# Embedding lookup, two-level field interactions and a three-layer top network

A Trainium2 kernel in raw Bass, and a series of changes to it. Each change is traced through the code, then its result is given.

The kernel takes 512 samples in four groups of 128. The GpSimd queue gathers embedding rows by indirect DMA; in groups 1 to 3, four fields are instead looked up by one-hot matmuls, and the vector engine masks and reduces the result. The vector engine transposes the embeddings into the PSUM banks `sg_a` and `sg_b` and builds `l` (squares, products, single fields), while `R` holds the fields in blocks for `t_block`, which multiplies the two on the tensor engine. The scalar engine copies the products out to `t_in` and `t_ac`, which feed `z` and then the top layers in `h1p` and `h2y` (the last group uses other banks too). Three ring banks are handed out in the order of the list `turns`, `bank_free` names the semaphore count that releases each one, and explicit semaphores order the other work between engines.

## The inputs

The reference program's inputs, by name, type and shape:

~~~text
dense_ctx: float32 [512, 16]
ids: int32 [512, 26]
tbl_0: float32 [12500, 32]
tbl_1: float32 [1250, 32]
tbl_2: float32 [1250, 32]
tbl_3: float32 [1000, 32]
tbl_4: float32 [12500, 32]
tbl_5: float32 [1000, 32]
tbl_6: float32 [1250, 32]
tbl_7: float32 [1250, 32]
tbl_8: float32 [1000, 32]
tbl_9: float32 [12500, 32]
tbl_10: float32 [1000, 32]
tbl_11: float32 [12500, 32]
tbl_12: float32 [125000, 32]
tbl_13: float32 [1000, 32]
tbl_14: float32 [12500, 32]
tbl_15: float32 [125000, 32]
tbl_16: float32 [12500, 32]
tbl_17: float32 [1000, 32]
tbl_18: float32 [1000, 32]
tbl_19: float32 [125000, 32]
tbl_20: float32 [125000, 32]
tbl_21: float32 [12500, 32]
tbl_22: float32 [1000, 32]
tbl_23: float32 [125000, 32]
tbl_24: float32 [125000, 32]
tbl_25: float32 [12500, 32]
W_top1: float32 [272, 512]
b_top1: float32 [512]
W_top2: float32 [512, 256]
b_top2: float32 [256]
W_top3: float32 [256, 1]
L0_rec_W1: float32 [128, 26, 26]
L0_rec_b1: float32 [128]
L0_rec_W2: float32 [128, 128, 26]
L0_rec_b2: float32 [128]
~~~

## The kernel

This version passes the check below.

~~~python
from contextlib import ExitStack
import concourse.bass as bass
from concourse import mybir
from concourse.alu_op_type import AluOpType as ALU
F32 = mybir.dt.float32
BF16 = mybir.dt.bfloat16
I32 = mybir.dt.int32
ACT = mybir.ActivationFunctionType
AX = mybir.AxisListType
P = 128
NF = 26
NH = NF // 2
K = 32
B = 512
G = B // P
NT = P // 4
PARTS = ((0, NH), (NH, NF - 2), (NF - 2, NF))
Q1 = (NH + 1) // 2
Q2 = NH - Q1
NIN = NH + Q1 * (Q1 - 1) // 2 + Q2 * (Q2 - 1) // 2
SGL = NIN
ONE = SGL + NH
HALF = 64
ACR = HALF
NX = Q1 * Q2
MC = ACR + NX
assert ONE + 2 == HALF
BLK = 4
NB = NT // BLK
XBLK = 8
TB = NB + NT // XBLK
LW = 2 * (HALF + NX)
L3_AT = 1
OH_AT = (4, 6)
WARM_CTX, WARM_VA = 9, 7
RING = 3
MIX = NX + NH * NH
PR = NIN + NX + NIN + 1
PR_ACROSS, PR_OWN, PR_ONE = NIN, NIN + NX, PR - 1
GR = NH * NF + NH * NH
GCH = (127, 128, 126, 126)
GC = len(GCH)
GOFF = tuple(sum(GCH[:i]) for i in range(GC))
assert sum(GCH) == GR and GOFF[2] <= NH * NF and GCH[2] == GCH[3]
H = 128
CTX = 16
SLOTS = P // CTX
CTX_SLOTS = ("hi", "mid", "lo", None, "hi", "mid", "hi", None)
D1, D2 = 512, 256
OH = (3, 5, 8, 10)
OH_G = 1
OCT = 8
OR = 1000 // OCT
M1, M2 = D1 // P, D2 // P
def inner_pairs():
    at, out = NH, []
    for q_first, q_end in ((0, Q1), (Q1, NH)):
        for p in range(q_first, q_end - 1):
            n = q_end - 1 - p
            out.append((at, p, p + 1, n))
            at += n
    assert at == NIN
    return out
def build(nc, a, y):
    with ExitStack() as ctx:
        def sb(name, shape, dt=F32):
            return ctx.enter_context(nc.sbuf_tensor(name, shape, dt))
        def sem(name):
            return ctx.enter_context(nc.semaphore(name))
        idx = sb("idx", [P, G, NF], I32)
        emb = sb("emb", [P, G, NF * K])
        l = sb("l", [P, NT, LW])
        R = sb("r", [P, NT, 4, NF])
        t_in = sb("t_in", [P, NF, P])
        t_ac = sb("t_ac", [P, NH, P])
        gram = sb("gram", [P, GC, P])
        ident = sb("ident", [P, P])
        w1 = sb("w1", [P, NF, NF])
        w2_room = sb("w2_room", [P, NF * PR])
        prod = w2_room[:, :].rearrange("p (j w) -> p j w", w=PR)
        w2t = sb("w2t", [P, NF, H])
        w1s = sb("w1s", [P, 2 * PR + MIX + NX])
        w1p = [w1s[:, 0:PR], w1s[:, PR + MIX + NX:]]
        w1x = [w1s[:, PR:PR + NX], w1s[:, PR + MIX:PR + MIX + NX]]
        w1ab = w1s[:, PR + NX:PR + MIX].rearrange("p (u v) -> p u v", v=NH)
        w1_of = [w1s[:, 0:PR + MIX], w1s[:, PR + NX:]]
        w1g = sb("w1g", [P, GR])
        mix = sb("mix", [P, NF, MIX])
        vh_in = sb("vh_in", [P, NF, P])
        vh_ac = sb("vh_ac", [P, NH, MC])
        v_in = sb("v_in", [P, NF, H])
        v_ac = sb("v_ac", [P, NH, H])
        wg = sb("wg", [P, GC, H])
        rows = sb("rows", [10, P])
        cols = sb("cols", [P, 10])
        kb = sb("kb", [P, 2])
        ctx_in = sb("ctx_in", [P, G, CTX])
        ctx_part = sb("ctx_part", [P, G, CTX], BF16)
        ctx_rest = [sb(f"ctx_rest{i}", [P, G, CTX]) for i in range(2)]
        ctx_x = sb("ctx_x", [P, G, SLOTS, CTX])
        ctx_t = sb("ctx_t", [P, G, P], BF16)
        wt1 = sb("wt1", [P, 2, D1])
        wt1c_in = sb("wt1c_in", [P, D1])
        wt1c_mid = sb("wt1c_mid", [P, D1], BF16)
        wt1c_rest = [sb("wt1c_rest", [P, D1]), wt1c_in]
        wt1c = sb("wt1c", [P, D1], BF16)
        wt2 = sb("wt2", [P, M1, D2])
        z = sb("z", [P, 2, P])
        h1 = sb("h1", [P, M1, P])
        h2 = sb("h2", [P, M2, P])
        yrow = sb("yrow", [1, B])
        octet = sb("octet", [P, len(OH), B - OH_G * P], I32)
        onehot = octet[:, :, :].bitcast(F32)
        small_tbl = sb("small_tbl", [P, len(OH), OCT * K])
        place_in = sb("place_in", [P, G - OH_G, len(OH)], I32)
        place = sb("place", [P, G - OH_G, len(OH)])
        mask = sb("mask", [P, G - OH_G, len(OH), OCT])
        iota_p = sb("iota_p", [P, 1], I32)
        iota_pf = sb("iota_pf", [P, 1])
        iota_a = sb("iota_a", [P, OCT], I32)
        iota_af = sb("iota_af", [P, OCT])
        masked = ctx_x[:, :, :, :].rearrange("p g s c -> p (g s c)").rearrange("p (f a d) -> p f a d", f=2, a=OCT)
        gram_dram = nc.dram_tensor("gram_scratch", [GR, P], F32, kind="Internal").ap()
        ring = [ctx.enter_context(nc.psum_tensor(f"ring{i}", [P, 512], F32)) for i in range(RING)]
        sg = [ctx.enter_context(nc.psum_tensor(f"sg_{x}", [P, 512], F32)) for x in "ab"]
        sgt = [bank[:, 0:NT * NH].rearrange("p (t f) -> p t f", f=NH) for bank in sg]
        zp = [None, ctx.enter_context(nc.psum_tensor("z2p", [P, 512], F32))[:, 0:P]]
        h1p = ctx.enter_context(nc.psum_tensor("h1p", [P, M1, P], F32))
        h2y = ctx.enter_context(nc.psum_tensor("h2y", [P, 4, P], F32))
        h2p, yp = [h2y[:, m, :] for m in range(M2)], h2y[0:1, M2, :]
        h2_tail, y_tail = [h1p[:, 0, :], h2p[1]], zp[1][0:1, :]
        ids_in = sem("ids_in")
        w2_in = sem("w2_in")
        w1_in = sem("w1_in")
        rows_in = sem("rows_in")
        ctx_loaded = sem("ctx_loaded")
        wt_in = sem("wt_in")
        wt1c_loaded = sem("wt1c_loaded")
        gathered = [[sem(f"gathered{g}_{c}") for c in range(3)] for g in range(G)]
        part_in = sem("part_in")
        ident_step = sem("ident_step")
        ctx_split = sem("ctx_split")
        wt1c_split = sem("wt1c_split")
        pre_done = sem("pre_done")
        pre_out = sem("pre_out")
        w1_ready = sem("w1_ready")
        vh_mixed = sem("vh_mixed")
        vh_ready = sem("vh_ready")
        zeroed = sem("zeroed")
        gap_zeroed = sem("gap_zeroed")
        singles = sem("singles")
        singles_out = sem("singles_out")
        r_ready = sem("r_ready")
        pairs = sem("pairs")
        t_done = sem("t_done")
        t_out = sem("t_out")
        gram_a_stored = sem("gram_a_stored")
        gram_b_stored = sem("gram_b_stored")
        gram_in = sem("gram_in")
        z2_done = sem("z2_done")
        z1_done = sem("z1_done")
        z1_ready = sem("z1_ready")
        z2_ready = sem("z2_ready")
        h1_done = sem("h1_done")
        h1_ready = sem("h1_ready")
        h2_done = sem("h2_done")
        h2_ready = sem("h2_ready")
        y_done = sem("y_done")
        y_ready = sem("y_ready")
        y_out = sem("y_out")
        octet_in = sem("octet_in")
        place_loaded = sem("place_loaded")
        small_in = sem("small_in")
        iota_ready = sem("iota_ready")
        octet_step = sem("octet_step")
        onehot_ready = sem("onehot_ready")
        picked = sem("picked")
        masked_ready = sem("masked_ready")
        picked_out = sem("picked_out")
        kb_ready = sem("kb_ready")
        def cut(count, most):
            return [(j, min(most, count - j)) for j in range(0, count, most)]
        pre = [("ctx", 0, 0), ("small", 0, 0)]
        pre += [("mix", x, 1) for x in range(NF)]
        pre += [("wg", 0, 0)]
        EARLY = len(pre)
        pre += [("v_ac", j, n) for j, n in cut(NH, 4)]
        LATE = len(pre)
        pre += [("v_in", j, n) for j, n in cut(NH, 4)]
        LATER = len(pre)
        pre += [("v_in", NH + j, n) for j, n in cut(NH, 4)]
        at = {b: n for n, b in enumerate(pre)}
        turns = [("pre", n) for n in range(EARLY)] + [("t", n) for n in range(TB)]
        def picks(g):
            return [("oh", (g - OH_G) * 2 + k) for k in range(2)] if OH_G <= g < G else []
        turns += [("pre", n) for n in range(EARLY, LATE)]
        turns += [("pre", n) for n in range(LATE, len(pre))] + [("z1", 0)]
        for g in range(1, G):
            for n in range(TB):
                turns += [("t", TB * g + n)]
                if n in OH_AT and picks(g + 1):
                    turns += [picks(g + 1)[OH_AT.index(n)]]
            turns += [("z1", g)]
        turn_of = {t: i for i, t in enumerate(turns)}
        def bank_of(kind, n):
            return ring[turn_of[kind, n] % RING]
        def bank_free(kind, n):
            i = turn_of[kind, n] - RING
            if i < 0:
                return None
            old, m = turns[i]
            return {"pre": pre_out, "t": t_out, "z1": z1_ready, "oh": picked_out}[old], m + 1
        def pick_bank(g, n):
            return [h1p, h2y][n][:, :, :].rearrange("p m b -> p (m b)") if g == 1 else bank_of("oh", n)[:, :]
        h1_tail = [bank[:, 0:P] for bank in ring if bank is not bank_of("z1", G - 1)] + [bank[:, 0:P] for bank in sg]
        MIX_OUT = [at[("mix", NH - 1, 1)] + 1, at[("mix", NF - 1, 1)] + 1]
        def rows_of(g, f0, f1):
            return sum(not (g >= OH_G and f in OH) for f in range(f0, f1))
        def lc(c, col, n):
            o = c * HALF + col if col < HALF else 2 * HALF + c * NX + col - HALF
            return l[:, :, o:o + n]
        def vcol(c, js, col, n):
            if col < HALF:
                return vh_in[:, js, c * HALF + col:c * HALF + col + n]
            return vh_ac[:, js, c * HALF + col - HALF:c * HALF + col - HALF + n]
        block = ctx.enter_context(nc.Block())
        @block.sync
        def _(sp):
            sp.dma_start(idx[:, :, :], a["ids"].rearrange("(g p) f -> p g f", p=P)).then_inc(ids_in, 16)
            sp.dma_start(w2t[:, :, :], a["L0_rec_W2"]).then_inc(w2_in, 16)
            sp.dma_start(w1[:, :, :], a["L0_rec_W1"]).then_inc(w1_in, 16)
            sp.dma_start(wt1[:, :, :], a["W_top1"][0:2 * P, :].rearrange("(c p) n -> p c n", p=P)).then_inc(wt_in, 16)
            for s in range(SLOTS):
                sp.dma_start(wt1c_in[s * CTX:(s + 1) * CTX, :], a["W_top1"][2 * P:2 * P + CTX, :]).then_inc(wt1c_loaded, 16)
            sp.dma_start(wt2[:, :, :], a["W_top2"].rearrange("(c p) n -> p c n", p=P)).then_inc(wt_in, 16)
            sp.dma_start(octet[0:OR, :, :], a["octet_ids"]).then_inc(octet_in, 16)
            sp.dma_start(place_in[:, :, :], a["place_ids"]).then_inc(place_loaded, 16)
            for i, f in enumerate(OH):
                sp.dma_start(small_tbl[0:OR, i, :], a[f"tbl_{f}"].rearrange("(r a) d -> r (a d)", a=OCT)).then_inc(small_in, 16)
            for g in range(G):
                for c, (f0, f1) in enumerate(PARTS):
                    sp.wait_ge(gathered[g][c], 16 * rows_of(g, f0, f1))
                    sp.sem_inc(part_in, 1)
            sp.wait_ge(y_ready, G)
            sp.dma_start(y.rearrange("b o -> o b"), yrow[:, :]).then_inc(y_out, 16)
            sp.wait_ge(y_out, 16)
        @block.gpsimd
        def _(pool):
            pool.memset(ident[:, :], 0.0).then_inc(ident_step, 1)
            pool.wait_ge(ident_step, 1)
            pool.affine_select(out=ident[:, :], in_=ident[:, :], compare_op=ALU.not_equal, fill=1.0, base=0,
                               pattern=[[-1, P]], channel_multiplier=1).then_inc(ident_step, 1)
            pool.iota(iota_p[:, :], pattern=[[0, 1]], base=0, channel_multiplier=1).then_inc(iota_ready, 1)
            pool.iota(iota_a[:, :], pattern=[[1, OCT]], base=0, channel_multiplier=0).then_inc(iota_ready, 1)
            pool.wait_ge(ids_in, 16)
            for g in range(G):
                for f in range(NF):
                    if g >= OH_G and f in OH:
                        continue
                    part = [c for c, (f0, f1) in enumerate(PARTS) if f0 <= f < f1][0]
                    pool.indirect_dma_start(
                        out=emb[:, g, f * K:(f + 1) * K], out_offset=None, in_=a[f"tbl_{f}"][:, :],
                        in_offset=bass.IndirectOffsetOnAxis(ap=idx[:, g, f:f + 1], axis=0),
                    ).then_inc(gathered[g][part], 16)
        @block.vector
        def _(dve):
            dve.memset(ctx_x[:, :, :, :], 0.0).then_inc(ctx_split, 1)
            for c in range(2):
                dve.memset(lc(c, ONE, 1), 1.0)
                dve.memset(lc(c, ONE + 1, 1), 0.0)
                dve.memset(vh_in[:, c * NH:(c + 1) * NH, c * HALF:(c + 1) * HALF], 0.0)
                dve.memset(vh_in[:, (1 - c) * NH:(2 - c) * NH, c * HALF + SGL:(c + 1) * HALF], 0.0)
            dve.memset(vh_ac[:, :, NX:HALF], 0.0)
            dve.memset(t_ac[P // 4:HALF, :, :], 0.0).then_inc(gap_zeroed, 1)
            dve.wait_ge(ctx_loaded, 16)
            x = ctx_in
            for n, part in enumerate(("hi", "mid", "lo")):
                dve.tensor_copy(ctx_part[:, :, :], x[:, :, :]).then_inc(ctx_split, 1)
                dve.wait_ge(ctx_split, 2 * n + 2)
                for s in range(SLOTS):
                    if CTX_SLOTS[s] == part:
                        last = dve.tensor_copy(ctx_x[:, :, s, :], ctx_part[:, :, :])
                if n < 2:
                    last = dve.tensor_tensor(ctx_rest[n][:, :, :], x[:, :, :], ctx_part[:, :, :], ALU.subtract)
                    x = ctx_rest[n]
                last.then_inc(ctx_split, 1)
                dve.wait_ge(ctx_split, 2 * n + 3)
            dve.memset(R[:, 0:NT // 2, :, :], 0.0)
            dve.wait_ge(w1_in, 16)
            dve.tensor_tensor(w1ab, w1[:, 0:NH, NH:NF], w1[:, NH:NF, 0:NH].rearrange("p v u -> p u v"), ALU.add)
            for c in range(2):
                o = c * NH
                last = dve.tensor_tensor(w1x[c].rearrange("p (u v) -> p u v", v=Q2), w1[:, o:o + Q1, o + Q1:o + NH],
                                         w1[:, o + Q1:o + NH, o:o + Q1].rearrange("p v u -> p u v"), ALU.add)
            last.then_inc(w1_ready, 1)
            dve.wait_ge(w1_ready, 1)
            w1flat = w1[:, :, :].rearrange("p u v -> p (u v)")
            for c in range(2):
                o = c * NH
                d0 = o * (NF + 1)
                pairs_of = w1p[1 - c]
                dve.tensor_copy(pairs_of[:, 0:NH], w1flat[:, d0:d0 + (NH - 1) * (NF + 1) + 1:NF + 1])
                for col, p, q, n in inner_pairs():
                    dve.tensor_tensor(pairs_of[:, col:col + n], w1[:, o + p, o + q:o + q + n],
                                      w1[:, o + q:o + q + n, o + p], ALU.add)
                last = dve.tensor_copy(pairs_of[:, PR_ACROSS:PR_OWN], w1x[c])
            last.then_inc(w1_ready, 1)
            dve.wait_ge(w1_ready, 2)
            for d in range(2):
                last = dve.tensor_copy(w1p[d][:, PR_OWN:PR_ONE], w1p[1 - d][:, 0:NIN])
            last.then_inc(w1_ready, 1)
            wga = w1g[:, 0:NH * NF].rearrange("p (u v) -> p u v", v=NF)
            dve.tensor_copy(wga[:, :, 0:NH], w1[:, 0:NH, 0:NH])
            dve.tensor_copy(wga[:, :, NH:NF], w1ab)
            dve.tensor_copy(w1g[:, NH * NF:GR].rearrange("p (u v) -> p u v", v=NH), w1[:, NH:NF, NH:NF]).then_inc(w1_ready, 1)
            def mixed(c, x0, x1, quarters):
                first, n = (0, NH * NH) if not quarters else (NH * NH, NX)
                if c == 0:
                    first = NX - first if not quarters else 0
                v = mix[:, c * NH + x0:c * NH + x1, first:first + n]
                return v.rearrange("p x (u v) -> p x u v", v=NH if not quarters else Q2)
            def mixed_terms(c):
                dve.wait_ge(pre_out, MIX_OUT[c])
                def m(x, xn, u, un):
                    v = mixed(c, x, x + xn, False)
                    return v[:, :, u:u + un, :] if c == 0 else v[:, :, :, u:u + un].rearrange("p x j u -> p x u j")
                def sums(dst, x, xn, u, un):
                    return dve.tensor_tensor(dst, m(x, xn, u, un), m(u, un, x, xn).rearrange("p q x j -> p x q j"), ALU.add)
                js = slice((1 - c) * NH, (2 - c) * NH)
                for p in range(NH):
                    dve.tensor_copy(vcol(c, js, p, 1).rearrange("p j o -> p (j o)"), m(p, 1, p, 1).rearrange("p a b j -> p (a b j)"))
                for col, p, q, n in inner_pairs():
                    sums(vcol(c, js, col, n).rearrange("p j (x q) -> p x q j", x=1), p, 1, q, n)
                for p in range(Q1):
                    last = sums(vcol(c, slice(0, NH), ACR + p * Q2, Q2).rearrange("p j (x q) -> p x q j", x=1), p, 1, Q1, Q2)
                last.then_inc(vh_mixed, 1)
            def add_unmixed(c):
                dve.wait_ge(pre_out, MIX_OUT[1])
                dve.wait_ge(vh_mixed, c + 1)
                js, w = slice((1 - c) * NH, (2 - c) * NH), prod[:, (1 - c) * NH:(2 - c) * NH, :]
                v, x = vcol(c, js, 0, NIN), vcol(c, slice(0, NH), ACR, NX)
                if c == 0:
                    dve.tensor_copy(vcol(c, js, ONE, 1), w[:, :, PR_ONE:PR])
                dve.tensor_tensor(v, v, w[:, :, 0:NIN], ALU.add)
                dve.tensor_tensor(x, x, w[:, :, PR_ACROSS:PR_OWN], ALU.add).then_inc(vh_ready, 1)
            def own_terms(c):
                for quarter, (x0, x1) in enumerate(((0, Q1), (Q1, NH))):
                    js = slice(c * NH + Q1, c * NH + NH) if quarter == 0 else slice(c * NH, c * NH + Q1)
                    def m(x, xn, u, un):
                        v = mixed(c, x, x + xn, True)
                        u -= x0
                        return v[:, :, u:u + un, :] if quarter == 0 else v[:, :, :, u:u + un].rearrange("p x j u -> p x u j")
                    for p in range(x0, x1):
                        dve.tensor_copy(vcol(c, js, p, 1).rearrange("p j o -> p (j o)"), m(p, 1, p, 1).rearrange("p a b j -> p (a b j)"))
                    for col, p, q, n in inner_pairs():
                        if x0 <= p < x1:
                            last = dve.tensor_tensor(
                                vcol(c, js, col, n).rearrange("p j (x q) -> p x q j", x=1),
                                m(p, 1, q, n), m(q, n, p, 1).rearrange("p q x j -> p x q j"), ALU.add)
                last.then_inc(vh_mixed, 1)
                dve.wait_ge(vh_mixed, 3 + c)
                js, w = slice(c * NH, (c + 1) * NH), prod[:, c * NH:(c + 1) * NH, :]
                v = vcol(c, js, 0, NIN)
                if c == 0:
                    dve.tensor_copy(vcol(c, js, ONE, 1), w[:, :, PR_ONE:PR])
                dve.tensor_tensor(v, v, w[:, :, PR_OWN:PR_ONE], ALU.add).then_inc(vh_ready, 1)
            def one_hot():
                dve.wait_ge(iota_ready, 2)
                dve.wait_ge(octet_in, 16)
                dve.tensor_copy(iota_pf[:, :], iota_p[:, :])
                dve.tensor_copy(iota_af[:, :], iota_a[:, :])
                dve.tensor_scalar(octet[0:OR, :, :], octet[0:OR, :, :], 3, None, ALU.logical_shift_right).then_inc(octet_step, 1)
                dve.wait_ge(place_loaded, 16)
                dve.tensor_scalar(place_in[:, :, :], place_in[:, :, :], OCT - 1, None, ALU.bitwise_and).then_inc(octet_step, 1)
                dve.wait_ge(octet_step, 2)
                dve.tensor_scalar(onehot[0:OR, :, :], octet[0:OR, :, :], iota_pf[0:OR, 0:1], None, ALU.is_equal).then_inc(onehot_ready, 1)
                dve.tensor_copy(place[:, :, :], place_in[:, :, :]).then_inc(octet_step, 1)
                dve.wait_ge(octet_step, 3)
                n = (G - OH_G) * len(OH)
                dve.tensor_tensor(mask[:, :, :, :].rearrange("p g f a -> p (g f) a"),
                                  place[:, :, :].rearrange("p g f -> p (g f)").unsqueeze(2).to_broadcast([P, n, OCT]),
                                  iota_af[:, :].unsqueeze(1).to_broadcast([P, n, OCT]), ALU.is_equal).then_inc(octet_step, 1)
                dve.wait_ge(octet_step, 4)
            def pick(g):
                for kind, n in picks(g):
                    k = n % 2
                    dve.wait_ge(picked, n + 1)
                    src = pick_bank(g, n).rearrange("p (f a d) -> p f a d", f=2, a=OCT)
                    pair = mask[:, g - OH_G, 2 * k:2 * k + 2, :].unsqueeze(3).to_broadcast([P, 2, OCT, K])
                    if n > 0:
                        dve.wait_ge(picked_out, n)
                    dve.tensor_tensor(masked, src, pair, ALU.mult).then_inc(masked_ready, 1)
                    dve.wait_ge(masked_ready, n + 1)
                    f0, f1 = OH[2 * k], OH[2 * k + 1]
                    dst = emb[:, g, :].rearrange("p (f d) -> p f d", d=K)[:, f0:f1 + 1:f1 - f0, :]
                    dve.tensor_reduce(dst, masked.rearrange("p f a d -> p f d a"), AX.X, ALU.add).then_inc(picked_out, 1)
            def take_part(g, part):
                f0, f1 = PARTS[part]
                c = f0 // NH
                o = f0 - c * NH
                w = f1 - f0
                dve.wait_ge(part_in, 3 * g + part + 1)
                if part == 0 and picks(g):
                    dve.wait_ge(picked_out, picks(g)[-1][1] + 1)
                dve.transpose(sgt[c][:, :, o:o + w].rearrange("p t f -> p f t"),
                              emb[:, g, f0 * K:f1 * K]).then_inc(singles, 1)
                if g > 0 and part == 0:
                    dve.wait_ge(t_done, TB * (g - 1) + NB)
                dve.wait_ge(singles, 3 * g + part + 1)
                dve.tensor_copy(lc(c, SGL + o, w), sgt[c][:, :, o:o + w]).then_inc(singles_out, 1)
            def fill_r(g, part):
                if g == 0:
                    return
                f0, f1 = PARTS[part]
                c = f0 // NH
                o, w = f0 - c * NH, f1 - f0
                if part == 0:
                    dve.wait_ge(t_done, TB * g)
                for q in range(4):
                    s = slice(K * q, K * (q + 1))
                    last = dve.tensor_copy(R[s, :, q, f0:f1], sgt[c][s, :, o:o + w])
                last.then_inc(r_ready, 1)
            def squares(c):
                return dve.tensor_tensor(lc(c, 0, NH), sgt[c], lc(c, SGL, NH), ALU.mult)
            def products(c, runs):
                for col, p, q, n in runs:
                    last = dve.tensor_tensor(lc(c, col, n), sgt[c][:, :, q:q + n],
                                             lc(c, SGL + p, 1).to_broadcast([P, NT, n]), ALU.mult)
                return last
            inner = inner_pairs()
            across = [(ACR + p * Q2, p, Q1, Q2) for p in range(Q1)]
            def build_a(g):
                take_part(g, 0)
                dve.wait_ge(singles_out, 3 * g + 1)
                squares(0)
                products(0, inner).then_inc(pairs, 1)
                fill_r(g, 0)
                products(0, across).then_inc(pairs, 1)
            def build_b(g):
                take_part(g, 1)
                fill_r(g, 1)
                take_part(g, 2)
                dve.wait_ge(singles_out, 3 * g + 3)
                squares(1)
                products(1, inner).then_inc(pairs, 1)
                fill_r(g, 2)
                products(1, across).then_inc(pairs, 1)
            def split_wt1c():
                mid, lo = slice(P // 2, 3 * P // 4), slice(3 * P // 4, P)
                low = slice(P // 2, P)
                dve.wait_ge(wt1c_loaded, 16 * SLOTS)
                dve.tensor_copy(wt1c[:, :], wt1c_in[:, :]).then_inc(wt1c_split, 1)
                dve.wait_ge(wt1c_split, 1)
                dve.tensor_tensor(wt1c_rest[0][low, :], wt1c_in[low, :], wt1c[low, :], ALU.subtract).then_inc(wt1c_split, 1)
                dve.wait_ge(wt1c_split, 2)
                dve.tensor_copy(wt1c[mid, :], wt1c_rest[0][mid, :])
                dve.tensor_copy(wt1c_mid[lo, :], wt1c_rest[0][lo, :]).then_inc(wt1c_split, 1)
                dve.wait_ge(wt1c_split, 3)
                dve.tensor_tensor(wt1c_rest[1][lo, :], wt1c_rest[0][lo, :], wt1c_mid[lo, :], ALU.subtract).then_inc(wt1c_split, 1)
                dve.wait_ge(wt1c_split, 4)
                dve.tensor_copy(wt1c[lo, :], wt1c_rest[1][lo, :]).then_inc(wt1c_split, 1)
            dve.memset(R[:, NT // 2:NT, :, :], 0.0).then_inc(zeroed, 1)
            split_wt1c()
            one_hot()
            build_a(0)
            mixed_terms(0)
            add_unmixed(0)
            build_b(0)
            mixed_terms(1)
            add_unmixed(1)
            own_terms(0)
            own_terms(1)
            pick(1)
            for g in range(1, G):
                build_a(g)
                build_b(g)
                pick(g + 1)
        @block.tensor
        def _(pe):
            def keep_warm(count):
                for _ in range(count):
                    pe.matmul(h1p[:, 0, :], ident[:, :], ident[:, :], start=True, stop=True)
            def prepare(n):
                kind, c, m = pre[n]
                ps = bank_of("pre", n)
                if bank_free("pre", n):
                    pe.wait_ge(*bank_free("pre", n))
                if kind == "small":
                    pe.wait_ge(rows_in, 16 * 5)
                    last = pe.transpose(ps[:, 0:10], rows[:, :], ident[0:10, 0:10])
                elif kind == "ctx":
                    keep_warm(WARM_CTX)
                    pe.wait_ge(ctx_split, 7)
                    for g in range(G):
                        last = pe.transpose(ps[:, g * P:(g + 1) * P], ctx_x[:, g, :, :].rearrange("p s c -> p (s c)"), ident[:, :])
                elif kind == "mix":
                    if c == 0:
                        pe.wait_ge(w1_ready, 3)
                        pe.wait_ge(pre_out, at[("small", 0, 0)] + 1)
                        pe.wait_ge(w2_in, 16)
                    last = pe.matmul(ps[:, 0:PR + MIX], w2t[:, c, :], w1_of[c // NH], start=True, stop=True)
                elif kind == "wg":
                    pe.wait_ge(w1_ready, 4)
                    for i in range(GC):
                        w = GCH[i]
                        last = pe.transpose(ps[0:w, i * H:(i + 1) * H], w1g[:, GOFF[i]:GOFF[i] + w], ident[:, :])
                else:
                    if kind == "v_ac":
                        pe.wait_ge(vh_ready, 2)
                    else:
                        pe.wait_ge(vh_ready, 3 if c < NH else 4)
                    v = {"v_ac": vh_ac, "v_in": vh_in}[kind]
                    for i in range(m):
                        last = pe.transpose(ps[0:v.shape[2], i * H:(i + 1) * H], v[:, c + i, :], ident[:, :])
                last.then_inc(pre_done, 1)
            def t_block(g, n, first):
                if n == 0:
                    pe.wait_ge(pairs, 4 * g + 3)
                    pe.wait_ge(r_ready, 3 * (g + 1))
                elif n == NB:
                    pe.wait_ge(pairs, 4 * (g + 1))
                pe.wait_ge(*bank_free("t", TB * g + n))
                ps = bank_of("t", TB * g + n)
                if n < NB:
                    for i in range(BLK):
                        t = n * BLK + i
                        fields = R[:, t, :, :].rearrange("p q f -> p (q f)")
                        s = slice(i * 4 * NF, (i + 1) * 4 * NF)
                        pe.matmul(ps[0:HALF, s], l[:, t, 0:HALF], fields, start=True, stop=True)
                        last = pe.matmul(ps[HALF:P, s], l[:, t, HALF:P], fields, start=True, stop=True)
                else:
                    for i in range(XBLK):
                        t = (n - NB) * XBLK + i
                        s = slice(i * 4 * NH, (i + 1) * 4 * NH)
                        pe.matmul(ps[0:NX, s], l[:, t, P:P + NX], R[:, t, :, NH:NF], start=True, stop=True)
                        last = pe.matmul(ps[HALF:HALF + NX, s], l[:, t, P + NX:LW], R[:, t, :, 0:NH], start=True, stop=True)
                last.then_inc(t_done, 1)
            def look_up(g, ks=(0, 1)):
                for kind, n in [p for p in picks(g) if p[1] % 2 in ks]:
                    if n == 0:
                        pe.wait_ge(onehot_ready, 1)
                        pe.wait_ge(small_in, 16 * len(OH))
                    if g > 1:
                        pe.wait_ge(*bank_free("oh", n))
                    ps = pick_bank(g, n)
                    for i in range(2):
                        f = 2 * (n % 2) + i
                        last = pe.matmul(ps[:, i * OCT * K:(i + 1) * OCT * K], onehot[0:OR, f, (g - OH_G) * P:(g - OH_G + 1) * P],
                                         small_tbl[0:OR, f, :], start=True, stop=True)
                    last.then_inc(picked, 1)
            def gram_part(g):
                pe.wait_ge(gram_in, 48 * (g + 1))
                pe.wait_ge(*bank_free("z1", g))
                for i in range(GC):
                    w = GCH[i]
                    last = pe.matmul(bank_of("z1", g)[:, 0:P], wg[0:w, i, :], gram[0:w, i, :], start=(i == 0), stop=(i == GC - 1))
                last.then_inc(z1_done, 1)
            def z_group(g, first, tail=False):
                def inner(j0, j1, start=False, stop=False):
                    for j in range(j0, j1):
                        last = pe.matmul(zp[1], v_in[:, j, :], t_in[:, j, :], start=(start and j == j0), stop=(stop and j == j1 - 1))
                    return last
                def across(start=False, stop=False):
                    for j in range(NH):
                        last = pe.matmul(zp[1], v_ac[0:MC, j, :], t_ac[0:MC, j, :], start=(start and j == 0), stop=(stop and j == NH - 1))
                    return last
                if first:
                    pe.wait_ge(t_out, TB * (g + 1))
                    pe.wait_ge(pre_out, LATE)
                    across(start=True)
                    for n in range(LATE, LATER):
                        prepare(n)
                    pe.wait_ge(pre_out, LATER)
                    inner(0, NH)
                    for n in range(LATER, len(pre)):
                        prepare(n)
                    gram_part(g)
                    pe.wait_ge(pre_out, len(pre))
                    inner(NH, NF, stop=True).then_inc(z2_done, 1)
                    return
                pe.wait_ge(t_out, TB * g + NB)
                inner(0, NF, start=True)
                pe.wait_ge(t_out, TB * (g + 1))
                if not tail:
                    across(stop=True).then_inc(z2_done, 1)
                    gram_part(g)
                    return
                across(stop=True).then_inc(z2_done, 1)
                gram_part(g)
                pe.wait_ge(z2_ready, g + 1)
                for m in range(M1):
                    pe.matmul(h1_tail[m], wt1c[:, m * P:(m + 1) * P], ctx_t[:, g, :], start=True, stop=False)
                    pe.matmul(h1_tail[m], wt1[:, 1, m * P:(m + 1) * P], z[:, 1, :], start=False, stop=False)
                pe.wait_ge(z1_ready, g + 1)
                for m in range(M1):
                    pe.matmul(h1_tail[m], wt1[:, 0, m * P:(m + 1) * P], z[:, 0, :],
                              start=False, stop=True).then_inc(h1_done, 1)
            def layer1(g):
                pe.wait_ge(z1_ready, g + 1)
                pe.wait_ge(z2_ready, g + 1)
                for m in range(M1):
                    s = slice(m * P, (m + 1) * P)
                    pe.matmul(h1p[:, m, :], wt1c[:, s], ctx_t[:, g, :], start=True, stop=False)
                    pe.matmul(h1p[:, m, :], wt1[:, 0, s], z[:, 0, :], start=False, stop=False)
                    last = pe.matmul(h1p[:, m, :], wt1[:, 1, s], z[:, 1, :], start=False, stop=True)
                last.then_inc(h1_done, 1)
            def layer2(g, out, tail=False):
                for m in range(M2):
                    for kc in range(M1):
                        if m == 0:
                            pe.wait_ge(h1_ready, M1 * g + kc + 1)
                        last = pe.matmul(out[m], wt2[:, kc, m * P:(m + 1) * P], h1[:, kc, :],
                                         start=(kc == 0), stop=(kc == M1 - 1))
                    if tail or m == M2 - 1:
                        last.then_inc(h2_done, 1)
            def layer3(g, out, tail=False):
                if not tail:
                    pe.wait_ge(h2_ready, M2 * (g + 1))
                for kc in range(M2):
                    if tail:
                        pe.wait_ge(h2_ready, M2 * g + kc + 1)
                    last = pe.matmul(out, cols[:, 6 + kc:7 + kc], h2[:, kc, :], start=(kc == 0), stop=(kc == M2 - 1))
                last.then_inc(y_done, 1)
            pe.wait_ge(ident_step, 2)
            for n in range(EARLY):
                prepare(n)
            look_up(1)
            for n in range(TB):
                t_block(0, n, True)
            for n in range(EARLY, LATE):
                prepare(n)
            z_group(0, True)
            pe.wait_ge(picked_out, len(picks(1)))
            pe.wait_ge(wt_in, 32)
            pe.wait_ge(wt1c_split, 5)
            for g in range(1, G - 1):
                layer1(g - 1)
                layer2(g - 1, h2p)
                for n in range(TB):
                    t_block(g, n, False)
                    if n == L3_AT:
                        layer3(g - 1, yp)
                    if n in OH_AT:
                        look_up(g + 1, (OH_AT.index(n),))
                z_group(g, False)
            layer1(G - 2)
            layer2(G - 2, h2p)
            for n in range(TB):
                t_block(G - 1, n, False)
                if n == L3_AT:
                    layer3(G - 2, yp)
            z_group(G - 1, False, tail=True)
            pe.wait_ge(y_ready, G - 1)
            layer2(G - 1, h2_tail, tail=True)
            layer3(G - 1, y_tail, tail=True)
        @block.scalar
        def _(act):
            act.dma_start(ctx_in[:, :, :], a["dense_ctx"].rearrange("(g p) c -> p g c", p=P)).then_inc(ctx_loaded, 16)
            act.dma_start(rows[0:4, :], a["b_top1"].rearrange("(r n) -> r n", n=P)).then_inc(rows_in, 16)
            act.dma_start(rows[4:6, :], a["b_top2"].rearrange("(r n) -> r n", n=P)).then_inc(rows_in, 16)
            act.dma_start(rows[6:8, :], a["W_top3"].rearrange("(r n) o -> r (n o)", n=P)).then_inc(rows_in, 16)
            act.dma_start(rows[8:9, :], a["L0_rec_b1"].rearrange("(r n) -> r n", n=P)).then_inc(rows_in, 16)
            act.dma_start(rows[9:10, :], a["L0_rec_b2"].rearrange("(r n) -> r n", n=P)).then_inc(rows_in, 16)
            def take_out(n):
                kind, c, m = pre[n]
                ps = bank_of("pre", n)
                act.wait_ge(pre_done, n + 1)
                if kind == "small":
                    for d in range(2):
                        act.copy(w1p[d][:, PR_ONE:PR], ps[:, 8:9])
                    last = act.copy(cols[:, :], ps[:, 0:10])
                elif kind == "ctx":
                    for g in range(G):
                        last = act.copy(ctx_t[:, g, :].rearrange("p (t q) -> p t q", q=4),
                                        ps[:, g * P:(g + 1) * P].rearrange("p (q t) -> p t q", q=4))
                elif kind == "mix":
                    unmixed, mixed = (0, PR) if c < NH else (MIX, 0)
                    act.copy(prod[:, c, :], ps[:, unmixed:unmixed + PR])
                    last = act.copy(mix[:, c, :], ps[:, mixed:mixed + MIX])
                elif kind == "wg":
                    for i in range(GC):
                        last = act.copy(wg[0:GCH[i], i, :], ps[0:GCH[i], i * H:(i + 1) * H])
                else:
                    r, dst = (MC, v_ac) if kind == "v_ac" else (P, v_in)
                    dst = dst[0:r, c:c + m, :]
                    last = act.copy(dst.rearrange("p j h -> p (j h)"), ps[0:r, 0:m * H])
                last.then_inc(pre_out, 1)
            def fill_r(part):
                f0, f1 = PARTS[part]
                c = f0 // NH
                o, w = f0 - c * NH, f1 - f0
                act.wait_ge(zeroed, 1)
                act.wait_ge(singles_out, part + 1)
                for q in range(4):
                    s = slice(K * q, K * (q + 1))
                    last = act.copy(R[s, :, q, f0:f1], lc(c, SGL + o, w)[s, :, :])
                last.then_inc(r_ready, 1)
            for n in range(EARLY):
                take_out(n)
            act.mul(kb[:, :], cols[:, 8:10], float(K)).then_inc(kb_ready, 1)
            for part in range(len(PARTS)):
                fill_r(part)
            act.wait_ge(kb_ready, 1)
            def copy_block(g, n):
                act.wait_ge(t_done, TB * g + n + 1)
                ps = bank_of("t", TB * g + n)
                if n < NB:
                    act.copy(t_in[:, :, n * 4 * BLK:(n + 1) * 4 * BLK],
                             ps[:, 0:BLK * 4 * NF].rearrange("p (x j) -> p j x", j=NF)).then_inc(t_out, 1)
                else:
                    if g == 0 and n == NB:
                        act.wait_ge(gap_zeroed, 1)
                    src = ps[:, 0:XBLK * 4 * NH].rearrange("p (x j) -> p j x", j=NH)
                    s = slice((n - NB) * 4 * XBLK, (n - NB + 1) * 4 * XBLK)
                    act.copy(t_ac[0:NX, :, s], src[0:NX, :, :])
                    act.copy(t_ac[HALF:HALF + NX, :, s], src[HALF:HALF + NX, :, :]).then_inc(t_out, 1)
            def gram_out(g):
                act.wait_ge(t_out, TB * g + NB)
                act.dma_start(gram_dram[0:NH * NF, :].rearrange("(u v) b -> u v b", v=NF),
                              t_in[SGL:SGL + NH, :, :]).then_inc(gram_a_stored, 16)
                act.dma_start(gram_dram[NH * NF:GR, :].rearrange("(u v) b -> u v b", v=NH),
                              t_in[HALF + SGL:HALF + SGL + NH, NH:NF, :]).then_inc(gram_b_stored, 16)
            def gram_turn(g):
                act.wait_ge(gram_a_stored, 16 * (g + 1))
                for i in range(2):
                    act.dma_start(gram[0:GCH[i], i, :], gram_dram[GOFF[i]:GOFF[i] + GCH[i], :]).then_inc(gram_in, 16)
                act.wait_ge(gram_b_stored, 16 * (g + 1))
                act.dma_start(gram[0:GCH[2], 2:GC, :],
                              gram_dram[GOFF[2]:GR, :].rearrange("(c p) b -> p c b", c=2)).then_inc(gram_in, 16)
            def z_copy(g, order):
                done, ready = (z1_done, z2_done), (z1_ready, z2_ready)
                for i in order:
                    act.wait_ge(done[i], g + 1)
                    src = zp[1] if i else bank_of("z1", g)[:, 0:P]
                    act.activation(z[:, i, :], src, ACT.Identity, bias=kb[:, i:i + 1]).then_inc(ready[i], 1)
            def relu1(g):
                act.wait_ge(h1_done, g + 1)
                for m in range(M1):
                    act.activation(h1[:, m, :], h1p[:, m, :], ACT.Relu, bias=cols[:, m:m + 1]).then_inc(h1_ready, 1)
            def relu2(g):
                act.wait_ge(h2_done, g + 1)
                for m in range(M2):
                    act.activation(h2[:, m, :], h2p[m], ACT.Relu, bias=cols[:, 4 + m:5 + m]).then_inc(h2_ready, 1)
            def y_copy(g, src):
                act.wait_ge(y_done, g + 1)
                yg = yrow[:, g * P:(g + 1) * P]
                act.copy(yg.rearrange("o (q t) -> o t q", q=4), src.rearrange("o (t q) -> o t q", q=4)).then_inc(y_ready, 1)
            for n in range(TB):
                copy_block(0, n)
                if n == NB:
                    gram_out(0)
            for n in range(EARLY, LATE):
                take_out(n)
            gram_turn(0)
            for n in range(LATE, len(pre)):
                take_out(n)
            z_copy(0, (0, 1))
            def group(g):
                relu1(g - 1)
                relu2(g - 1)
                for n in range(TB):
                    copy_block(g, n)
                    if n == NB:
                        gram_out(g)
                    if n == L3_AT:
                        y_copy(g - 1, yp)
                gram_turn(g)
            for g in range(1, G - 1):
                group(g)
                z_copy(g, (1, 0))
            group(G - 1)
            z_copy(G - 1, (1, 0))
            for m in range(M1):
                act.wait_ge(h1_done, G - 1 + m + 1)
                act.activation(h1[:, m, :], h1_tail[m], ACT.Relu, bias=cols[:, m:m + 1]).then_inc(h1_ready, 1)
            for m in range(M2):
                act.wait_ge(h2_done, G - 1 + m + 1)
                act.activation(h2[:, m, :], h2_tail[m], ACT.Relu, bias=cols[:, 4 + m:5 + m]).then_inc(h2_ready, 1)
            y_copy(G - 1, y_tail)
_INS = (["dense_ctx", "ids"] + [f"tbl_{f}" for f in range(NF)]
        + ["W_top1", "b_top1", "W_top2", "b_top2", "W_top3", "L0_rec_W1", "L0_rec_b1", "L0_rec_W2", "L0_rec_b2", "octet_ids", "place_ids"])
def kernel(**inputs):
    import numpy as _np
    import concourse.bacc as _bacc
    from concourse import mybir as _mybir
    from concourse.bass_utils import run_bass_kernel_spmd as _run
    inputs = dict(inputs)
    by_field = _np.transpose(_np.asarray(inputs["ids"])[OH_G * P:, list(OH)])
    inputs["octet_ids"] = _np.broadcast_to(by_field, (OR,) + by_field.shape)
    inputs["place_ids"] = _np.transpose(by_field.reshape(len(OH), G - OH_G, P), (2, 1, 0))
    nc = _bacc.Bacc("TRN2", target_bir_lowering=False, num_devices=1)
    arrays, args = {}, {}
    for name in _INS:
        x = inputs[name] if name != "L0_rec_W2" else _np.transpose(_np.asarray(inputs[name]), (1, 2, 0))
        x = _np.ascontiguousarray(x)
        arrays[f"in_{name}"] = x
        args[name] = nc.dram_tensor(f"in_{name}", x.shape, _mybir.dt.from_np(x.dtype), kind="ExternalInput").ap()
    y = nc.dram_tensor("out_y", (B, 1), _mybir.dt.float32, kind="ExternalOutput").ap()
    build(nc, args, y)
    r = _run(nc, [arrays], core_ids=[0])
    return r.results[0]["out_y"]
~~~

## The check

Each version is built for the chip and then run in the instruction-level simulator with its race detector on. The run must end, and the outputs must be finite and agree with the reference within bounds. A version can fail by a data race (a PSUM bank conflict among them), a semaphore race, a deadlock, NaN or inf, wrong values, a read of memory that it has not written, or a refusal by the build. The simulator fills memory that was never written with NaN and refuses most reads of bytes that still belong to an earlier tile.

## Change 1, to the kernel above

~~~diff
--- before.py
+++ after.py
@@ -193,7 +193,7 @@
         turns = [("pre", n) for n in range(EARLY)] + [("t", n) for n in range(TB)]
         def picks(g):
             return [("oh", (g - OH_G) * 2 + k) for k in range(2)] if OH_G <= g < G else []
-        turns += [("pre", n) for n in range(EARLY, LATE)]
+        turns += [("pre", n) for n in range(EARLY, LATE)] + picks(1)
         turns += [("pre", n) for n in range(LATE, len(pre))] + [("z1", 0)]
         for g in range(1, G):
             for n in range(TB):
@@ -210,8 +210,6 @@
                 return None
             old, m = turns[i]
             return {"pre": pre_out, "t": t_out, "z1": z1_ready, "oh": picked_out}[old], m + 1
-        def pick_bank(g, n):
-            return [h1p, h2y][n][:, :, :].rearrange("p m b -> p (m b)") if g == 1 else bank_of("oh", n)[:, :]
         h1_tail = [bank[:, 0:P] for bank in ring if bank is not bank_of("z1", G - 1)] + [bank[:, 0:P] for bank in sg]
         MIX_OUT = [at[("mix", NH - 1, 1)] + 1, at[("mix", NF - 1, 1)] + 1]
         def rows_of(g, f0, f1):
@@ -385,7 +383,7 @@
                 for kind, n in picks(g):
                     k = n % 2
                     dve.wait_ge(picked, n + 1)
-                    src = pick_bank(g, n).rearrange("p (f a d) -> p f a d", f=2, a=OCT)
+                    src = bank_of("oh", n)[:, :].rearrange("p (f a d) -> p f a d", f=2, a=OCT)
                     pair = mask[:, g - OH_G, 2 * k:2 * k + 2, :].unsqueeze(3).to_broadcast([P, 2, OCT, K])
                     if n > 0:
                         dve.wait_ge(picked_out, n)
@@ -402,6 +400,8 @@
                 dve.wait_ge(part_in, 3 * g + part + 1)
                 if part == 0 and picks(g):
                     dve.wait_ge(picked_out, picks(g)[-1][1] + 1)
+                if g == 1 and part == 0:
+                    dve.wait_ge(r_ready, 3)
                 dve.transpose(sgt[c][:, :, o:o + w].rearrange("p t f -> p f t"),
                               emb[:, g, f0 * K:f1 * K]).then_inc(singles, 1)
                 if g > 0 and part == 0:
@@ -540,9 +540,8 @@
                     if n == 0:
                         pe.wait_ge(onehot_ready, 1)
                         pe.wait_ge(small_in, 16 * len(OH))
-                    if g > 1:
-                        pe.wait_ge(*bank_free("oh", n))
-                    ps = pick_bank(g, n)
+                    pe.wait_ge(*bank_free("oh", n))
+                    ps = bank_of("oh", n)
                     for i in range(2):
                         f = 2 * (n % 2) + i
                         last = pe.matmul(ps[:, i * OCT * K:(i + 1) * OCT * K], onehot[0:OR, f, (g - OH_G) * P:(g - OH_G + 1) * P],
@@ -624,13 +623,12 @@
             pe.wait_ge(ident_step, 2)
             for n in range(EARLY):
                 prepare(n)
-            look_up(1)
             for n in range(TB):
                 t_block(0, n, True)
             for n in range(EARLY, LATE):
                 prepare(n)
+            look_up(1)
             z_group(0, True)
-            pe.wait_ge(picked_out, len(picks(1)))
             pe.wait_ge(wt_in, 32)
             pe.wait_ge(wt1c_split, 5)
             for g in range(1, G - 1):
@@ -690,10 +688,10 @@
                 c = f0 // NH
                 o, w = f0 - c * NH, f1 - f0
                 act.wait_ge(zeroed, 1)
-                act.wait_ge(singles_out, part + 1)
+                act.wait_ge(singles, part + 1)
                 for q in range(4):
                     s = slice(K * q, K * (q + 1))
-                    last = act.copy(R[s, :, q, f0:f1], lc(c, SGL + o, w)[s, :, :])
+                    last = act.copy(R[s, :, q, f0:f1], sgt[c][s, :, o:o + w])
                 last.then_inc(r_ready, 1)
             for n in range(EARLY):
                 take_out(n)
~~~

The first one-hot lookups move into the PSUM ring and run later, and the scalar engine's `fill_r` now reads `sgt` after `singles` instead of `l` after `singles_out`. Two things are to be checked: whether group 1's transposes overwrite `sgt` only after those `fill_r` reads finish, and whether `picks(1)` in `turns` matches the order in which the tensor engine takes banks and `bank_free` releases them.

Group 1's first transpose stands behind `dve.wait_ge(r_ready, 3)`, and the scalar engine's `fill_r` posts `r_ready` once for each of three parts. Group 1 therefore overwrites neither `sgt` bank early. `picks(1)` takes turns 45 and 46, behind the `v_ac` turns 41 to 44, just as `look_up(1)` follows their `prepare` calls. Turns 45 and 46 wait for `pre_out` 31 and 32, and turns 48 and 49 for `picked_out` 1 and 2. Both places hold.

What decides is who else reads `sgt` in group 0. `fill_r(0)` waits only for `zeroed` and for `singles` at 1, posted by the part 0 transpose. Behind that transpose the vector engine still runs the copy into `lc`, `squares(0)`, the inner products and the across products up to p = 6. All of these read `sgt[0]`, bank `sg_a`, on 128 partitions. No wait separates them from `act.copy(R[s, :, q, f0:f1], sgt[c][s, :, o:o + w])`.

The Trainium skill, page "PSUM — Partial Sum Buffer", counts two engines' reads of one bank and quadrant as a collision. Part 1 repeats this on `sg_b`, but part 0 comes first.

Verdict: it fails with a data race.

Result: the version failed with a data race.

~~~text
PsumBankConflict: PSUM bank conflict (core 0): Activation READ(sg_a) and the earlier DVE READ(sg_a) both use PSUM bank 3, partitions 0-31, and nothing orders them: the earlier instruction is DVE instruction #92 and engine Activation is only synchronized with DVE instructions through #72. Two engines may not access one 2048-byte PSUM bank within the same 32-partition quadrant at the same time, reads included and whether or not their bytes overlap (here partitions 0-127 on DVE and 0-31 on Activation): the bank is one single-ported RAM per partition and the hardware does not arbitrate. On trn2 the NEFF runs to completion and NRT reports TRAINIUM_NC_ERROR_TYPE_PSUM_COLLISION (NRT_EXEC_COMPLETED_WITH_ERR, code 1004), a colliding read can return corrupted data and a colliding Activation or DVE write is mostly dropped; measured for every pairing of a PE write, an Activation read or write and a DVE read or write in one block, clean across quadrants and across banks. Order the two with a semaphore wait, or put them on different banks. (neuron-cc's scheduler fences such pairs, in a pass concourse does not run; Tile serializes the accesses to each PSUM bank.)
[cut]
~~~

## Change 2, to the kernel above

~~~diff
--- before.py
+++ after.py
@@ -193,7 +193,7 @@
         turns = [("pre", n) for n in range(EARLY)] + [("t", n) for n in range(TB)]
         def picks(g):
             return [("oh", (g - OH_G) * 2 + k) for k in range(2)] if OH_G <= g < G else []
-        turns += [("pre", n) for n in range(EARLY, LATE)]
+        turns += [("pre", n) for n in range(EARLY, LATE)] + picks(1)
         turns += [("pre", n) for n in range(LATE, len(pre))] + [("z1", 0)]
         for g in range(1, G):
             for n in range(TB):
@@ -385,7 +385,7 @@
                 for kind, n in picks(g):
                     k = n % 2
                     dve.wait_ge(picked, n + 1)
-                    src = pick_bank(g, n).rearrange("p (f a d) -> p f a d", f=2, a=OCT)
+                    src = bank_of("oh", n)[:, :].rearrange("p (f a d) -> p f a d", f=2, a=OCT)
                     pair = mask[:, g - OH_G, 2 * k:2 * k + 2, :].unsqueeze(3).to_broadcast([P, 2, OCT, K])
                     if n > 0:
                         dve.wait_ge(picked_out, n)
@@ -540,9 +540,8 @@
                     if n == 0:
                         pe.wait_ge(onehot_ready, 1)
                         pe.wait_ge(small_in, 16 * len(OH))
-                    if g > 1:
-                        pe.wait_ge(*bank_free("oh", n))
-                    ps = pick_bank(g, n)
+                    pe.wait_ge(*bank_free("oh", n))
+                    ps = bank_of("oh", n)
                     for i in range(2):
                         f = 2 * (n % 2) + i
                         last = pe.matmul(ps[:, i * OCT * K:(i + 1) * OCT * K], onehot[0:OR, f, (g - OH_G) * P:(g - OH_G + 1) * P],
@@ -624,13 +623,12 @@
             pe.wait_ge(ident_step, 2)
             for n in range(EARLY):
                 prepare(n)
-            look_up(1)
             for n in range(TB):
                 t_block(0, n, True)
             for n in range(EARLY, LATE):
                 prepare(n)
+            look_up(1)
             z_group(0, True)
-            pe.wait_ge(picked_out, len(picks(1)))
             pe.wait_ge(wt_in, 32)
             pe.wait_ge(wt1c_split, 5)
             for g in range(1, G - 1):
~~~

The first one-hot lookups move from `h1p` and `h2y` into ring banks, `look_up(1)` runs after the `v_ac` turns, and the tensor engine's `picked_out` wait before `layer1` goes. Two things are to be checked: whether every ring user's `bank_free` wait still names its bank's previous reader, and whether `layer1(0)` and `layer2(0, h2p)` can write `h1p` and `h2y` without that wait.

`turns` now holds 29 early entries (0 to 28), twelve `t` (29 to 40), four `v_ac` (41 to 44), two `oh` (45, 46), eight `v_in` (47 to 54), then `z1`. The tensor engine's calls follow the same order. With `RING` at 3, turns 45 and 46 wait for `pre_out` 31 and 32, the scalar engine's reads of turns 42 and 43. Turns 48 and 49 wait for `picked_out` 1 and 2; `tensor_reduce` posts it behind the `masked_ready` wait, so the multiply has finished with the bank. The vector engine's `pre_out` waits ahead of `pick(1)` end at 28, so it reaches `pick(1)` without needing turn 45 or later, and no circle forms.

`pick` and `look_up` both use `bank_of("oh", n)`, so the vector engine no longer touches `h1p` or `h2y`. Ahead of `layer1(0)` only `keep_warm`, on the tensor engine itself, has written `h1p`, and nothing has used `h2y`. Their readers `relu1`, `relu2`, `y_copy` and the last loop over `h2_tail` all wait for counts that these layers post. The removed wait protected nothing that remains.

Verdict: it passes the check.

Result: the version passed the check.

## Change 3, on top of change 2

~~~diff
--- before.py
+++ after.py
@@ -210,8 +210,6 @@
                 return None
             old, m = turns[i]
             return {"pre": pre_out, "t": t_out, "z1": z1_ready, "oh": picked_out}[old], m + 1
-        def pick_bank(g, n):
-            return [h1p, h2y][n][:, :, :].rearrange("p m b -> p (m b)") if g == 1 else bank_of("oh", n)[:, :]
         h1_tail = [bank[:, 0:P] for bank in ring if bank is not bank_of("z1", G - 1)] + [bank[:, 0:P] for bank in sg]
         MIX_OUT = [at[("mix", NH - 1, 1)] + 1, at[("mix", NF - 1, 1)] + 1]
         def rows_of(g, f0, f1):
@@ -268,8 +266,7 @@
             for c in range(2):
                 dve.memset(lc(c, ONE, 1), 1.0)
                 dve.memset(lc(c, ONE + 1, 1), 0.0)
-                dve.memset(vh_in[:, c * NH:(c + 1) * NH, c * HALF:(c + 1) * HALF], 0.0)
-                dve.memset(vh_in[:, (1 - c) * NH:(2 - c) * NH, c * HALF + SGL:(c + 1) * HALF], 0.0)
+                dve.memset(vh_in[:, :, c * HALF + SGL:(c + 1) * HALF], 0.0)
             dve.memset(vh_ac[:, :, NX:HALF], 0.0)
             dve.memset(t_ac[P // 4:HALF, :, :], 0.0).then_inc(gap_zeroed, 1)
             dve.wait_ge(ctx_loaded, 16)
@@ -404,17 +401,11 @@
                     dve.wait_ge(picked_out, picks(g)[-1][1] + 1)
                 dve.transpose(sgt[c][:, :, o:o + w].rearrange("p t f -> p f t"),
                               emb[:, g, f0 * K:f1 * K]).then_inc(singles, 1)
-                if g > 0 and part == 0:
-                    dve.wait_ge(t_done, TB * (g - 1) + NB)
+                if g > 0 and part < 2:
+                    dve.wait_ge(t_done, TB * g)
                 dve.wait_ge(singles, 3 * g + part + 1)
                 dve.tensor_copy(lc(c, SGL + o, w), sgt[c][:, :, o:o + w]).then_inc(singles_out, 1)
-            def fill_r(g, part):
-                if g == 0:
-                    return
-                f0, f1 = PARTS[part]
-                c = f0 // NH
-                o, w = f0 - c * NH, f1 - f0
-                if part == 0:
+                if g > 0 and part == 0:
                     dve.wait_ge(t_done, TB * g)
                 for q in range(4):
                     s = slice(K * q, K * (q + 1))
@@ -433,17 +424,13 @@
                 take_part(g, 0)
                 dve.wait_ge(singles_out, 3 * g + 1)
                 squares(0)
-                products(0, inner).then_inc(pairs, 1)
-                fill_r(g, 0)
-                products(0, across).then_inc(pairs, 1)
+                products(0, inner + across).then_inc(pairs, 2)
             def build_b(g):
                 take_part(g, 1)
-                fill_r(g, 1)
                 take_part(g, 2)
                 dve.wait_ge(singles_out, 3 * g + 3)
                 squares(1)
                 products(1, inner).then_inc(pairs, 1)
-                fill_r(g, 2)
                 products(1, across).then_inc(pairs, 1)
             def split_wt1c():
                 mid, lo = slice(P // 2, 3 * P // 4), slice(3 * P // 4, P)
@@ -461,6 +448,7 @@
                 dve.tensor_copy(wt1c[lo, :], wt1c_rest[1][lo, :]).then_inc(wt1c_split, 1)
             dve.memset(R[:, NT // 2:NT, :, :], 0.0).then_inc(zeroed, 1)
             split_wt1c()
+            dve.wait_ge(zeroed, 1)
             one_hot()
             build_a(0)
             mixed_terms(0)
@@ -524,10 +512,8 @@
                 if n < NB:
                     for i in range(BLK):
                         t = n * BLK + i
-                        fields = R[:, t, :, :].rearrange("p q f -> p (q f)")
-                        s = slice(i * 4 * NF, (i + 1) * 4 * NF)
-                        pe.matmul(ps[0:HALF, s], l[:, t, 0:HALF], fields, start=True, stop=True)
-                        last = pe.matmul(ps[HALF:P, s], l[:, t, HALF:P], fields, start=True, stop=True)
+                        last = pe.matmul(ps[:, i * 4 * NF:(i + 1) * 4 * NF], l[:, t, 0:P],
+                                         R[:, t, :, :].rearrange("p q f -> p (q f)"), start=True, stop=True)
                 else:
                     for i in range(XBLK):
                         t = (n - NB) * XBLK + i
@@ -683,21 +669,9 @@
                     dst = dst[0:r, c:c + m, :]
                     last = act.copy(dst.rearrange("p j h -> p (j h)"), ps[0:r, 0:m * H])
                 last.then_inc(pre_out, 1)
-            def fill_r(part):
-                f0, f1 = PARTS[part]
-                c = f0 // NH
-                o, w = f0 - c * NH, f1 - f0
-                act.wait_ge(zeroed, 1)
-                act.wait_ge(singles_out, part + 1)
-                for q in range(4):
-                    s = slice(K * q, K * (q + 1))
-                    last = act.copy(R[s, :, q, f0:f1], lc(c, SGL + o, w)[s, :, :])
-                last.then_inc(r_ready, 1)
             for n in range(EARLY):
                 take_out(n)
             act.mul(kb[:, :], cols[:, 8:10], float(K)).then_inc(kb_ready, 1)
-            for part in range(len(PARTS)):
-                fill_r(part)
             act.wait_ge(kb_ready, 1)
             def copy_block(g, n):
                 act.wait_ge(t_done, TB * g + n + 1)
~~~

The change narrows the `vh_in` memsets to the columns from `SGL`, moves all `R` fills into `take_part`, merges the `t_block` matmul pairs and deletes the unused `pick_bank`. Two things are to be checked: whether every `vh_in` element that `own_terms` adds to has been written beforehand, and whether `R` is filled only after its memset and after the previous group's `t_block` reads.

`mixed_terms(c)` writes all 49 columns of half c, but only in the other half's rows. In its own rows, `own_terms(c)` writes by quarters: rows 7 to 12 get columns 0 to 6 and 13 to 33, and rows 0 to 6 get columns 7 to 12 and 34 to 48. The new memset covers every row, but only columns 49 to 63 of each half.

Then `own_terms(0)` runs `dve.tensor_tensor(v, v, w[:, :, PR_OWN:PR_ONE], ALU.add)` with `v = vcol(c, js, 0, NIN)` over all thirteen rows. Rows 0 to 6 have 28 columns and rows 7 to 12 have 21 that no instruction has written; row 0, column 0 of `vh_in` is one. `add_unmixed` reads only the other half's rows, and the tensor engine's `v_in` transposes wait for `vh_ready` 3 or 4, so this add is the first read of them.

`R` holds: the vector engine waits for `zeroed` before its first fill, and for g > 0 part 0 waits for `t_done` 12·g, the end of the previous group's blocks. The add still takes unwritten `vh_in` bytes into the weights that become `v_in`.

Verdict: it reads memory that it has not written, or goes out of bounds.

Result: the version read memory that it had not written, or went out of bounds.

~~~text
RuntimeError: Attempt to read data for sbuf tensor vh_in (id: 20) accessed memory that's partially uninitialized
~~~

## Change 4, to the kernel above

~~~diff
--- before.py
+++ after.py
@@ -624,13 +624,12 @@
             pe.wait_ge(ident_step, 2)
             for n in range(EARLY):
                 prepare(n)
-            look_up(1)
             for n in range(TB):
                 t_block(0, n, True)
             for n in range(EARLY, LATE):
                 prepare(n)
+            look_up(1)
             z_group(0, True)
-            pe.wait_ge(picked_out, len(picks(1)))
             pe.wait_ge(wt_in, 32)
             pe.wait_ge(wt1c_split, 5)
             for g in range(1, G - 1):
~~~

The change moves `look_up(1)` from before group 0's `t_block` calls to just before `z_group(0, True)`, and removes the tensor engine's `picked_out` wait that followed. Two things are to be checked: whether `pick(1)` has finished reading `h1p` and `h2y` before `layer1(0)` and `layer2(0, h2p)` write them, and whether the later lookup leaves no circular wait between the tensor and vector engines.

For g equal to 1, `pick_bank` returns `h1p` for n = 0 and `h2y` for n = 1. The vector engine reads `h1p` in `dve.tensor_tensor(masked, src, pair, ALU.mult)`, the instruction that follows the last add of `own_terms(1)`. Its end becomes visible through `masked_ready` and `picked_out`.

Between `look_up(1)` and `layer1(0)` the tensor engine waits for `t_out`, `pre_out`, `vh_ready` 3 and 4, `gram_in`, `wt_in`, `wt1c_split`, `z1_ready` and `z2_ready`. The furthest vector instruction these cover is the add that posts `vh_ready` 4, one short of the multiply. The scalar engine's counts depend on no `picked_out` either. So the first matmul of `layer1(0)`, into `h1p[:, m, :]`, has no order against the multiply's read of that bank. `layer2(0, h2p)` stands likewise to `h2y`, but `layer1` comes first.

The second place holds: `look_up(1)` waits only for `onehot_ready` and `small_in`, and the vector engine reaches `pick(1)` needing `pre_out` no higher than 28, so no circle forms. The unordered write to `h1p` remains.

Verdict: it fails with a data race.

Result: the version failed with a data race.

~~~text
PsumBankConflict: PSUM bank conflict (core 0): PE WRITE(h1p) and the earlier DVE READ(h1p) both use PSUM bank 6, partitions 0-31, and nothing orders them: the earlier instruction is DVE instruction #234 and engine PE is only synchronized with DVE instructions through #233. Two engines may not access one 2048-byte PSUM bank within the same 32-partition quadrant at the same time, reads included and whether or not their bytes overlap (here partitions 0-127 on DVE and 0-127 on PE): the bank is one single-ported RAM per partition and the hardware does not arbitrate. On trn2 the NEFF runs to completion and NRT reports TRAINIUM_NC_ERROR_TYPE_PSUM_COLLISION (NRT_EXEC_COMPLETED_WITH_ERR, code 1004), a colliding read can return corrupted data and a colliding Activation or DVE write is mostly dropped; measured for every pairing of a PE write, an Activation read or write and a DVE read or write in one block, clean across quadrants and across banks. Order the two with a semaphore wait, or put them on different banks. (neuron-cc's scheduler fences such pairs, in a pass concourse does not run; Tile serializes the accesses to each PSUM bank.)
[cut]
~~~

## Change 5, on top of change 2

~~~diff
--- before.py
+++ after.py
@@ -210,8 +210,6 @@
                 return None
             old, m = turns[i]
             return {"pre": pre_out, "t": t_out, "z1": z1_ready, "oh": picked_out}[old], m + 1
-        def pick_bank(g, n):
-            return [h1p, h2y][n][:, :, :].rearrange("p m b -> p (m b)") if g == 1 else bank_of("oh", n)[:, :]
         h1_tail = [bank[:, 0:P] for bank in ring if bank is not bank_of("z1", G - 1)] + [bank[:, 0:P] for bank in sg]
         MIX_OUT = [at[("mix", NH - 1, 1)] + 1, at[("mix", NF - 1, 1)] + 1]
         def rows_of(g, f0, f1):
@@ -404,17 +402,11 @@
                     dve.wait_ge(picked_out, picks(g)[-1][1] + 1)
                 dve.transpose(sgt[c][:, :, o:o + w].rearrange("p t f -> p f t"),
                               emb[:, g, f0 * K:f1 * K]).then_inc(singles, 1)
-                if g > 0 and part == 0:
-                    dve.wait_ge(t_done, TB * (g - 1) + NB)
+                if g > 0 and part < 2:
+                    dve.wait_ge(t_done, TB * g)
                 dve.wait_ge(singles, 3 * g + part + 1)
                 dve.tensor_copy(lc(c, SGL + o, w), sgt[c][:, :, o:o + w]).then_inc(singles_out, 1)
-            def fill_r(g, part):
-                if g == 0:
-                    return
-                f0, f1 = PARTS[part]
-                c = f0 // NH
-                o, w = f0 - c * NH, f1 - f0
-                if part == 0:
+                if g > 0 and part == 0:
                     dve.wait_ge(t_done, TB * g)
                 for q in range(4):
                     s = slice(K * q, K * (q + 1))
@@ -433,17 +425,13 @@
                 take_part(g, 0)
                 dve.wait_ge(singles_out, 3 * g + 1)
                 squares(0)
-                products(0, inner).then_inc(pairs, 1)
-                fill_r(g, 0)
-                products(0, across).then_inc(pairs, 1)
+                products(0, inner + across).then_inc(pairs, 2)
             def build_b(g):
                 take_part(g, 1)
-                fill_r(g, 1)
                 take_part(g, 2)
                 dve.wait_ge(singles_out, 3 * g + 3)
                 squares(1)
                 products(1, inner).then_inc(pairs, 1)
-                fill_r(g, 2)
                 products(1, across).then_inc(pairs, 1)
             def split_wt1c():
                 mid, lo = slice(P // 2, 3 * P // 4), slice(3 * P // 4, P)
@@ -461,6 +449,7 @@
                 dve.tensor_copy(wt1c[lo, :], wt1c_rest[1][lo, :]).then_inc(wt1c_split, 1)
             dve.memset(R[:, NT // 2:NT, :, :], 0.0).then_inc(zeroed, 1)
             split_wt1c()
+            dve.wait_ge(zeroed, 1)
             one_hot()
             build_a(0)
             mixed_terms(0)
@@ -683,21 +672,9 @@
                     dst = dst[0:r, c:c + m, :]
                     last = act.copy(dst.rearrange("p j h -> p (j h)"), ps[0:r, 0:m * H])
                 last.then_inc(pre_out, 1)
-            def fill_r(part):
-                f0, f1 = PARTS[part]
-                c = f0 // NH
-                o, w = f0 - c * NH, f1 - f0
-                act.wait_ge(zeroed, 1)
-                act.wait_ge(singles_out, part + 1)
-                for q in range(4):
-                    s = slice(K * q, K * (q + 1))
-                    last = act.copy(R[s, :, q, f0:f1], lc(c, SGL + o, w)[s, :, :])
-                last.then_inc(r_ready, 1)
             for n in range(EARLY):
                 take_out(n)
             act.mul(kb[:, :], cols[:, 8:10], float(K)).then_inc(kb_ready, 1)
-            for part in range(len(PARTS)):
-                fill_r(part)
             act.wait_ge(kb_ready, 1)
             def copy_block(g, n):
                 act.wait_ge(t_done, TB * g + n + 1)
~~~

All `R` fills move into the vector engine's `take_part`, the scalar engine's `fill_r` is removed, the first two `pairs` increments merge into one of 2, and the unused `pick_bank` goes. Two things are to be checked: whether `zeroed` and `t_done` order each `R` write after the memset and the previous group's reads, and whether the `pairs` and `r_ready` counts still match the waits in `t_block`.

The second `R` memset posts `zeroed`, and the first memset stands ahead of it in the same strict FIFO queue. `dve.wait_ge(zeroed, 1)` precedes `one_hot()` and so every fill. For g > 0, `take_part(g, 0)` waits for `t_done` at 12·g, the last of the previous group's twelve blocks, ahead of its writes to `l` and `R`. Parts 1 and 2 follow in the same stream. The ring turns of those blocks need nothing of the vector engine later than `pick(g)`, which precedes `build_a(g)`, so this wait closes no circle. Each fill reads `sgt` behind its own `singles` wait.

`last.then_inc(r_ready, 1)` runs once per part, three times a group, and the scalar engine adds nothing now, so `3 * (g + 1)` is exact. `build_a` posts 2 on its last across product, giving `4 * g + 2`; `build_b` posts 1 behind inner and 1 behind across. The wait for `4 * g + 3` covers `l` columns 0 to 127, and `4 * (g + 1)` also covers 128 to 211. `pick_bank` had no caller.

Verdict: it passes the check.

Result: the version passed the check.

## Change 6, to the kernel above

~~~diff
--- before.py
+++ after.py
@@ -629,8 +629,8 @@
                 t_block(0, n, True)
             for n in range(EARLY, LATE):
                 prepare(n)
+            look_up(1)
             z_group(0, True)
-            pe.wait_ge(picked_out, len(picks(1)))
             pe.wait_ge(wt_in, 32)
             pe.wait_ge(wt1c_split, 5)
             for g in range(1, G - 1):
~~~

The change adds a second `look_up(1)` call before `z_group(0, True)`, keeps the earlier call, and removes the tensor engine's `picked_out` wait. Two things are to be checked: whether the `picked` count still matches the lookup that each `dve.wait_ge(picked, n + 1)` in `pick` stands for, and whether `h1p` and `h2y` go unwritten by the tensor engine while `pick(1)` reads them.

Each lookup entry posts `picked` once. The first `look_up(1)` raises it to 1 and 2, the second to 3 and 4. `pick(1)` waits for 1 and 2, so the first call alone releases it and its waits say nothing of the second. `pick(2)` waits for 3 and 4, which the second call supplies before `look_up(2)` has written its ring banks. The count is two too high, but `pick(2)` stands behind `build_b(1)`, so this fault is met later.

`pick(1)` reads `h1p` in its first multiply, just behind `own_terms(1)`. The second `look_up(1)` waits for `onehot_ready` at 1 and `small_in` at 64, counts that the first call already required; `if g > 1` skips `bank_free`. It then writes 512 columns of `h1p`, in two matmuls of 256.

The furthest vector instruction that the tensor engine has waited for is the add posting `vh_ready` 2, in `add_unmixed(1)`. `own_terms(0)`, `own_terms(1)` and the multiply all come after it. Nothing orders the new write of `h1p` against the multiply's read.

Verdict: it fails with a data race.

Result: the version failed with a data race.

~~~text
PsumBankConflict: PSUM bank conflict (core 0): PE WRITE(h1p) and the earlier DVE READ(h1p) both use PSUM bank 6, partitions 0-31, and nothing orders them: the earlier instruction is DVE instruction #234 and engine PE is only synchronized with DVE instructions through #182. Two engines may not access one 2048-byte PSUM bank within the same 32-partition quadrant at the same time, reads included and whether or not their bytes overlap (here partitions 0-127 on DVE and 0-127 on PE): the bank is one single-ported RAM per partition and the hardware does not arbitrate. On trn2 the NEFF runs to completion and NRT reports TRAINIUM_NC_ERROR_TYPE_PSUM_COLLISION (NRT_EXEC_COMPLETED_WITH_ERR, code 1004), a colliding read can return corrupted data and a colliding Activation or DVE write is mostly dropped; measured for every pairing of a PE write, an Activation read or write and a DVE read or write in one block, clean across quadrants and across banks. Order the two with a semaphore wait, or put them on different banks. (neuron-cc's scheduler fences such pairs, in a pass concourse does not run; Tile serializes the accesses to each PSUM bank.)
[cut]
~~~
